# A change to a kernel

A Trainium2 kernel in Tile for eight cores. Each change is traced through the code before it is run; then its result is given, and at the end why.

## The inputs

From the reference program:

~~~python
kernel_name = 'mk_prb_d1_jaxref_r4_88d2cc'
~~~

The reference program's inputs, by name, type and shape, before any split over the cores:

~~~text
L0_attn_x: bfloat16 [16, 512, 256]
L0_attn_Wq: bfloat16 [256, 256]
L0_attn_Wk: bfloat16 [256, 256]
L0_attn_Wv: bfloat16 [256, 256]
L0_attn_Wo: bfloat16 [256, 256]
L0_attn_qn_w: bfloat16 [16]
L0_attn_kn_w: bfloat16 [16]
L0_ffn_centroids: bfloat16 [8, 256]
L0_ffn_ln_g: bfloat16 [256]
L0_ffn_ln_b: bfloat16 [256]
L0_ffn_w1: bfloat16 [8, 256, 1024]
L0_ffn_b1: bfloat16 [8, 1024]
L0_ffn_w2: bfloat16 [8, 1024, 256]
L0_ffn_b2: bfloat16 [8, 256]
~~~

## The kernel

This version passes the check below. Parts that the changes do not touch are left out, as marked.

~~~python
import numpy as np
from statistics import NormalDist
import concourse.bass as bass
import concourse.tile as tile
from concourse import mybir
F32 = mybir.dt.float32
BF16 = mybir.dt.bfloat16
I32 = mybir.dt.int32
ALU = mybir.AluOpType
ACT = mybir.ActivationFunctionType
AX = mybir.AxisListType
GROUPS = [list(range(8))]
SH8 = ("core_a", "core_b", "hbm")
ZS = 33.0
ROUNDS = 3
NS = 24
HALFWIN = 16.0
def input_shard_spec():
    return {
        "L0_ffn_w1": (SH8, None, None),
        "L0_ffn_b1": (SH8, None),
        "L0_ffn_w2": (SH8, None, None),
        "L0_ffn_b2": (SH8, None),
    }
class Plan:
    def __init__(self, nc, t0):
        self.names = {id(nc.vector): "V", id(nc.scalar): "S", id(nc.gpsimd): "G", id(nc.tensor): "T", id(nc.sync): "D"}
        self.t = dict.fromkeys("VSGTD", t0)
        self.acc = {}
        self.pools = {}
        self.order = {}
        self.live = {}
        self.done = set()
        self.lock = None
        self.table = None
    def can_alloc(self, tag):
        o, n = self.order.setdefault(tag, []), self.pools[tag][1]
        return len(o) < n or o[-n] not in self.live
    def alloc(self, tag, shape, dt, name):
        tile = self.pools[tag][0](shape, dt, name)
        o, n = self.order[tag], self.pools[tag][1]
        if len(o) >= n:
            self.acc[tile.tensor.name] = self.acc.get(o[-n], [])
        o.append(tile.tensor.name)
        self.live[tile.tensor.name] = tag
        return tile
    def free(self, tile):
        self.live.pop(tile.tensor.name)
    @staticmethod
    def span(ap):
        off = ap.offset
        if not isinstance(off, int):
            return 0, 1 << 30
        dims = [tuple(d) for d in ap.ap]
        inner = dims[1:]
        if dims[0][0] > 0:
            off %= dims[0][0]
        return off, off + sum(abs(s) * (n - 1) for s, n in inner if isinstance(s, int)) + 1
    def accesses(self, op):
        f, a, k = op
        res = []
        seq = [("out" if i == 0 else "in", v) for i, v in enumerate(a)] + list(k.items())
        for key, v in seq:
            if v is None:
                continue
            if hasattr(v, "ap") and hasattr(v, "axis"):
                v = v.ap
            if hasattr(v, "tensor") and hasattr(v, "ap"):
                lo, hi = self.span(v)
                res.append((v.tensor.name, lo, hi, key in ("out", "accum_out"), v))
        return res
    @staticmethod
    def size(ap):
        n = 1
        for _, c in list(ap.ap)[1:]:
            n *= c
        return n
    def cost(self, eng, op, acc):
        f, a, k = op
        name = f.__name__
        outs = [x[4] for x in acc if x[3]]
        n = max(self.size(x[4]) for x in acc)
        if eng == "D":
            return 0.06, 2.0
        if name == "indirect_dma_start":
            return 0.96, 2.2
        if eng == "T":
            n = self.size(outs[0])
            f32 = any(x[4].dtype == F32 for x in acc if not x[3])
            rows = list(acc[1][4].ap)[0][1]
            return 0.03 + n * 0.00083 * (4 if f32 and name == "matmul" else 1.5 if f32 else 1) * (0.5 if rows == 32 else 1), 0
        if eng == "S":
            c = 0.14 + 0.000746 * n
            fn = str(k["func"])
            tab = "g" if "elu" in fn else "e" if "Copy" not in fn else self.table
            if tab != self.table and self.table:
                c += 1.28
            return c, 0
        fast = all(x[4].dtype == BF16 and "PSUM" not in str(x[4].space) for x in acc if self.size(x[4]) > 8)
        if eng == "G":
            return 0.1 + n * 0.0011, 0
        if fast:
            return 0.07 + n * (0.0003 if name in ("tensor_scalar", "tensor_copy") else 0.00052), 0
        return 0.07 + n * 0.00104, 0
    def ready(self, eng, acc):
        t = 0.0
        for name, lo, hi, wr, _ in acc:
            for l, h, end, e, w in self.acc.get(name, ()):
                if (w or wr) and l < hi and lo < h:
                    t = max(t, end + (0.0 if e == eng == "T" else 0.13 if e == eng else 0.22))
        return t
    def issue(self, eng, op, acc, rdy):
        f, a, k = op
        c, lat = self.cost(eng, op, acc)
        s = max(self.t[eng], rdy)
        self.t[eng] = s + c
        if eng == "S":
            fn = str(k["func"])
            if "Copy" not in fn:
                self.table = "g" if "elu" in fn else "e"
        for name, lo, hi, wr, _ in acc:
            l = self.acc.get(name, [])
            if wr:
                l = [x for x in l if not (lo <= x[0] and x[1] <= hi)]
            if len(l) > 40:
                l = l[-40:]
            self.acc[name] = l + [(lo, hi, s + c + lat, eng, wr)]
        print("PL", eng, [x[0] for x in acc if x[3]][:1], round(s, 2), round(c, 2)); f(*a, **k)
        return s
    def handle(self, v):
        if v[0] == "mark":
            return True, None
        if v[0] == "wait":
            return v[1] in self.done, None
        if v[0] == "alloc":
            return (True, self.alloc(*v[1])) if self.can_alloc(v[1][0]) else (False, None)
# ... lines 137 to 142 left out
    def now(self, gen, marks=None):
        reply = None
        while True:
            try:
                v = gen.send(reply)
            except StopIteration:
                return
            reply = None
            if v[0] == "op":
                v[1][0](*v[1][1], **v[1][2])
            elif v[0] == "call":
                v[1]()
            else:
                ok, reply = self.handle(v)
                assert ok, v
                if v[0] == "mark" and marks is not None:
                    marks -= 1
                    if marks == 0:
                        return
    def run(self, seqs):
        heads = {}
        reply = {}
        seqs = {n: (g, b) for n, g, b in seqs}
        while seqs:
            best = None
            moved = True
            while moved:
                moved = False
                for n in list(seqs):
                    while n in seqs and (n not in heads or heads[n][0] not in ("op", "call")):
                        if n in heads:
                            ok, r = self.handle(heads[n])
                            if not ok:
                                break
                            reply[n] = r
                        moved = True
                        try:
                            v = seqs[n][0].send(reply.pop(n, None))
                        except StopIteration:
                            del seqs[n]
                            heads.pop(n, None)
                            break
                        if v[0] == "op":
                            acc = self.accesses(v[1])
                            eng = self.names[id(v[1][0].__self__)]
                            v = ("op", v[1], eng, acc)
                        heads[n] = v
            for n in seqs:
                v = heads[n]
                if v[0] == "op":
                    _, op, eng, acc = v
                    if eng == "S" and self.lock not in (None, n):
                        continue
                    rdy = self.ready(eng, acc)
                elif v[0] == "call":
                    eng, op, acc = v[2], v, [(x, 0, 1 << 30, False, None) for x in v[3]]
                    rdy = self.ready(eng, acc)
                else:
                    continue
                key = max(self.t[eng], rdy) - seqs[n][1]
                if best is None or key < best[0]:
                    best = (key, n, eng, op, acc, rdy)
            if best is None:
                if not seqs:
                    return
                raise RuntimeError("no sequence can go on: " + str({n: heads[n][:2] for n in seqs}))
            _, n, eng, op, acc, rdy = best
            if op[0] == "call":
                s = max(self.t[eng], rdy)
                self.t[eng] = s + op[5]
                for x in op[4]:
                    self.acc.setdefault(x, []).append((0, 1 << 30, s + op[6], eng, True))
                op[1]()
            else:
                self.issue(eng, op, acc, rdy)
            del heads[n]
def op(f, *a, **k):
    return "op", (f, a, k)
def call(f, eng, reads, writes, dur, lat):
    return "call", f, eng, reads, writes, dur, lat
MARK = ("mark",)
def wait(e):
    return "wait", e
def alloc(*a):
    return "alloc", a
def free(t):
    return "free", t
def kernel(tc, ins, outs):
    nc = tc.nc
    with nc.allow_non_contiguous_dma("small parameter loads"):
        _body(tc, nc, ins, outs)
def _body(tc, nc, ins, outs):
# ... lines 235 to 237 left out
    V, S, G, T = nc.vector, nc.scalar, nc.gpsimd, nc.tensor
# ... lines 239 to 251 left out
    def row(v):
        return np.broadcast_to(np.asarray(v, float).reshape(-1), (128, np.size(v)))
# ... lines 254 to 267 left out
    sc_all = nc.dram_tensor("sc_all", [8, 8, 1024], F32)
    h_all = nc.dram_tensor("h_all", [2, 8, 128, 1024], BF16)
    slot_d = nc.dram_tensor("slot_d", [8448, 1], I32)
    ktok_d = nc.dram_tensor("ktok_d", [8192, 8], F32)
    from contextlib import ExitStack
    with ExitStack() as es:
        P = es.enter_context(tc.sbuf_pool(name="P", bufs=1))
        W = es.enter_context(tc.sbuf_pool(name="W", bufs=2))
# ... lines 276 to 279 left out
        def ptile(shape, dt, name):
            return P.tile(shape, dt, name=name)
        def gps(shape, dt, name):
            return ps_g.tile(shape, dt, name=name, tag="g")
        def cps(shape, dt, name):
            return ps_c.tile(shape, dt, name=name, tag="c")
# ... lines 286 to 299 left out
        def C(n):
            return cst[:, offs[n][0]:offs[n][1]]
# ... lines 302 to 311 left out
        G.tensor_scalar(out=idb[:], in0=iod[:], scalar1=0.0, scalar2=None, op0=ALU.is_equal)
# ... lines 313 to 317 left out
        io256b = ptile([128, 256], BF16, "io256b")
        G.tensor_copy(out=io256b[:], in_=io256[:])
# ... lines 320 to 322 left out
        xnT = ptile([128, 8, 2, 128], BF16, "xnT")
# ... lines 324 to 328 left out
        key = ptile([128, 8, 8], F32, "key")
        kT = ptile([8, 1024], F32, "kT")
        RE = {mybir.EngineType.PE, mybir.EngineType.DVE, mybir.EngineType.Activation}
        def stats(h):
            js = slice(h * 4, h * 4 + 4)
            for j in range(h * 4, h * 4 + 4):
                yield op(V.bn_stats, out=st[:, j, :], in_=xo[:, j, :])
            for j in range(h * 4, h * 4 + 4):
                yield op(V.bn_aggr, out=mv[:, j, :], in_=st[:, j, :])
        def r12(h):
            js = slice(h * 4, h * 4 + 4)
            yield op(S.activation, out=rr[:, 2, js], in_=mv[:, js, 1], func=ACT.Ln, scale=1.0 + 1e-5, bias=eps10[:])
            yield op(S.activation, out=rr[:, 1, js], in_=rr[:, 2, js], func=ACT.Exp, scale=-0.5)
        def xnorm(b):
            for j in range(b * 4, b * 4 + 4):
                yield op(V.tensor_scalar, out=xn[:, j, :], in0=xo[:, j, :], scalar1=mean[:, j:j + 1], scalar2=rr[:, 0, j:j + 1], op0=ALU.subtract, op1=ALU.mult)
        def r1(h):
            js = slice(h * 4, h * 4 + 4)
            yield op(S.activation, out=rr[:, 3, js], in_=mv[:, js, 1], func=ACT.Ln, bias=eps5[:])
            yield op(S.activation, out=rr[:, 0, js], in_=rr[:, 3, js], func=ACT.Exp, scale=-0.5)
        def aps_(shape, dt, name):
            return ps_s.tile(shape, dt, name=name, tag="sp")
        WT = {}
        def wtr(n):
            WT[n] = ptile([128, 2, 256], BF16, "T" + n)
            wps = yield alloc("g", [128, 2, 256], BF16, "wps")
            for a in range(2):
                for k in range(2):
                    yield op(T.transpose, wps[:, k, a * 128:(a + 1) * 128], wraw[n][:, a, k * 128:(k + 1) * 128], idb[:])
            yield op(V.tensor_copy, out=WT[n][:], in_=wps[:])
            yield free(wps)
        qkf = ptile([128, 2], F32, "qkf")
        qw = ptile([128, 1], F32, "qw")
        mq = ptile([128, 2], F32, "mq")
        hsel = ptile([128, 32], BF16, "hsel")
        hexp = ptile([128, 128], BF16, "hexp")
        qh = ptile([128, 2, 1024], BF16, "qh")
        kh = ptile([128, 2, 2, 1024], BF16, "kh")
        R = {}
        def prologue(b):
            bs = slice(b * 512, b * 512 + 512)
            def evac(out, in_):
                if b == 0:
                    return op(S.activation, out=out, in_=in_, func=ACT.Copy)
                else:
                    return op(V.tensor_copy, out=out, in_=in_)
            xps = yield alloc("s", [128, 4, 2, 128], BF16, "xps2")
            for j in range(4):
                for k in range(2):
                    yield op(T.transpose, xps[:, j, k, :], xn[:, b * 4 + j, k * 128:(k + 1) * 128], idb[:])
            yield evac(xnT[:, b * 4:b * 4 + 4], xps[:])
            yield free(xps)
            plan.done.add(("xnT", b))
            yield MARK
            if b == 1:
                yield wait(("qk", 0))
            qk = W.tile([128, 4, 512], BF16, name="qk", bufs=1)
            sq = W.tile([128, 4, 512], BF16, name="sq", tag="sqrs", bufs=1)
            for ni, n in enumerate(["Wk", "Wq"]):
                qps = yield alloc("s", [128, 2, 512], F32, "qps")
                for dt in range(2):
                    for k in range(2):
                        yield op(T.matmul, qps[:, dt, :], lhsT=WT[n][:, k, dt * 128:(dt + 1) * 128], rhs=xnT[:, b * 4:b * 4 + 4, k, :], start=(k == 0), stop=(k == 1))
                yield evac(qk[:, ni * 2:ni * 2 + 2, :], qps[:])
                yield free(qps)
                yield op(V.tensor_tensor, out=sq[:, ni * 2:ni * 2 + 2, :], in0=qk[:, ni * 2:ni * 2 + 2, :], in1=qk[:, ni * 2:ni * 2 + 2, :], op=ALU.mult)
                yield MARK
            msp = yield alloc("g", [128, 512], F32, "msp")
            for i in range(4):
                yield op(T.matmul, msp[32 * i:32 * i + 32, :], lhsT=hsel[:], rhs=sq[:, i, :], start=True, stop=True)
            rl = W.tile([128, 512], F32, name="rl", bufs=1)
            yield op(S.activation, out=rl[:], in_=msp[:], func=ACT.Ln, bias=epsr[:])
            yield free(msp)
            rsq = W.tile([128, 512], BF16, name="rsq", bufs=1)
            yield op(S.activation, out=rsq[:], in_=rl[:], func=ACT.Exp, scale=-0.5)
            yield MARK
            rs = W.tile([128, 4, 512], BF16, name="rs", tag="sqrs", bufs=1)
            for ni in range(2):
                rp = yield alloc("s", [128, 2, 512], F32, "rp")
                for dt in range(2):
                    i = ni * 2 + dt
                    yield op(T.matmul, rp[:, dt, :], lhsT=hexp[32 * i:32 * i + 32, :], rhs=rsq[32 * i:32 * i + 32, :], start=True, stop=True)
                yield evac(rs[:, ni * 2:ni * 2 + 2, :], rp[:])
                yield free(rp)
                if ni == 0:
                    kn = qk[:, 0:2, :]
                    yield op(V.tensor_tensor, out=kn, in0=kn, in1=rs[:, 0:2, :], op=ALU.mult)
                    yield op(V.tensor_scalar, out=kh[:, :, 0, bs], in0=kn, scalar1=mq[:, 0:1], scalar2=None, op0=ALU.mult)
                else:
                    yield op(V.tensor_tensor, out=qh[:, :, bs], in0=qk[:, 2:4, :], in1=rs[:, 2:4, :], op=ALU.mult)
                yield MARK
            yield op(V.tensor_scalar, out=kh[:, :, 1, bs], in0=kn, scalar1=mq[:, 1:2], scalar2=None, op0=ALU.mult)
            plan.done.add(("qk", b))
        def values(b):
            yield wait(("xnT", b))
            for j in range(b * 4, b * 4 + 4, 2):
                vps = yield alloc("g", [128, 2, 256], F32, "vps")
                for i in range(2):
                    for k in range(2):
                        yield op(T.matmul, vps[:, i, :], lhsT=xnT[:, j + i, k, :], rhs=WT["Wv"][:, k, :], start=(k == 0), stop=(k == 1))
                yield op(V.tensor_copy, out=va[:, j:j + 2, :, 0:16], in_=vps[:].rearrange("p j (h d) -> p j h d", d=16))
                yield free(vps)
            plan.done.add(("v", b))
        ons = {}
        probs = {}
        def exponentials(units):
            for b, dt, pr in units:
                yield wait(("qk", b))
                for gg in range(2):
                    probs[b, dt, pr, gg] = []
                    for kt in range(4):
                        sp = yield alloc("s", [128, 2, 512], F32, "sp")
                        for g2 in range(2):
                            g = gg * 2 + g2
                            yield op(T.matmul, sp[:, g2, :], lhsT=kh[32 * g:32 * g + 32, dt, pr, b * 512 + kt * 128:b * 512 + (kt + 1) * 128], rhs=qh[32 * g:32 * g + 32, dt, b * 512:b * 512 + 512], start=True, stop=True)
                        pt = yield alloc("pt", [128, 2, 512], BF16, "pt")
                        yield op(S.activation, out=pt[:], in_=sp[:], func=ACT.Exp)
                        yield free(sp)
                        probs[b, dt, pr, gg].append(pt)
                    plan.done.add(("pt", b, dt, pr, gg))
        def averages(units):
            for b, dt, pr in units:
                yield wait(("v", b))
                if b not in ons:
                    ons[b] = W.tile([128, 4, 256], BF16, name="on")
                for gg in range(2):
                    yield wait(("pt", b, dt, pr, gg))
                    if gg == 0:
                        oacc = yield alloc("o", [128, 4, 4, 17], F32, "oacc")
                    pts = probs[b, dt, pr, gg]
                    for g in (2 * gg, 2 * gg + 1):
                        hd = dt * 8 + 2 * g + pr
                        for qt in range(4):
                            for kt in range(4):
                                yield op(T.matmul, oacc[:, qt, g, :], lhsT=pts[kt][:, g % 2, qt * 128:(qt + 1) * 128], rhs=va[:, b * 4 + kt, hd, :], start=(kt == 0), stop=(kt == 3))
                    for pt in pts:
                        yield free(pt)
                rc = W.tile([128, 4, 4], F32, name="rc")
                yield op(V.reciprocal, out=rc[:], in_=oacc[:, :, :, 16])
                yield op(V.tensor_tensor, out=ons[b][:].rearrange("p q (d g r e) -> p q d g r e", d=2, g=4, r=2)[:, :, dt, :, pr, :], in0=oacc[:, :, :, 0:16], in1=rc[:].unsqueeze(3).to_broadcast([128, 4, 4, 16]), op=ALU.mult)
                yield free(oacc)
                if (dt, pr) == (1, 1):
                    plan.done.add(("on", b))
        def epilogue(b):
            yield wait(("on", b))
            yield wait("xx")
            for qt in range(4):
                j = b * 4 + qt
                tps = yield alloc("g", [128, 2, 128], BF16, "tps")
                for k in range(2):
                    yield op(T.transpose, tps[:, k, :], ons[b][:, qt, k * 128:(k + 1) * 128], idb[:])
                oT = W.tile([128, 2, 128], BF16, name="oT")
                yield op(V.tensor_copy, out=oT[:], in_=tps[:])
                yield free(tps)
                aps = yield alloc("g", [128, 256], F32, "aps")
                for k in range(2):
                    yield op(T.matmul, aps[:], lhsT=oT[:, k, :], rhs=WT["Wo"][:, k, :], start=(k == 0), stop=(k == 1))
                yield op(V.tensor_tensor, out=xx[:, j, :], in0=aps[:], in1=xx[:, j, :], op=ALU.add)
                yield free(aps)
                yield MARK
            plan.done.add(("ep", b))
        trib = ptile([128, 128], BF16, "trib")
        G.tensor_copy(out=trib[:], in_=C("tri"))
# ... lines 492 to 499 left out
        nc.sync.dma_start(out=b1[:], in_=ins["L0_ffn_b1"][0, :].rearrange("(k p) -> p k", p=128))
        b2 = ptile([128, 256], BF16, "b2")
        nc.sync.dma_start(out=b2[:], in_=ins["L0_ffn_b2"][0, :].partition_broadcast(128))
        w1 = ptile([128, 2, 1024], BF16, "w1")
        nc.sync.dma_start(out=w1[:], in_=ins["L0_ffn_w1"][0, :, :].rearrange("(k p) f -> p k f", p=128))
        w2 = ptile([128, 8, 256], BF16, "w2")
        nc.sync.dma_start(out=w2[:], in_=ins["L0_ffn_w2"][0, :, :].rearrange("(k p) f -> p k f", p=128))
        tie_t = ptile([128, 2, 256], F32, "tie_t")
        nc.sync.dma_start(out=tie_t[:].rearrange("p a b -> p (a b)"), in_=tie_d[:, :])
        G.tensor_copy(out=hsel[:], in_=C("hsel"))
        G.tensor_copy(out=hexp[:], in_=C("hexp"))
        xx = ptile([128, 8, 256], F32, "xx")
        K = ptile([128, 8, 64], F32, "K")
        plan = Plan(nc, 25.5)
        plan.pools = {"g": (gps, 2), "c": (cps, 1), "s": (aps_, 2), "o": (lambda s, d, n: ps_o.tile(s, d, name=n), 1), "pt": (lambda s, d, n: W.tile(s, d, name=n, bufs=10), 10)}
        D = ptile([128, 16, 64], F32, "D")
# ... lines 516 to 523 left out
        G.tensor_copy(out=th0[:], in_=C("th0"))
# ... lines 525 to 530 left out
        G.tensor_copy(out=pl[:, :, 0], in_=C("cols")[:, 2:3].to_broadcast([128, 8]))
# ... lines 532 to 535 left out
        G.tensor_copy(out=lngf[:], in_=lng[:])
        G.tensor_copy(out=lnbf[:], in_=lnb[:])
        G.tensor_copy(out=b1f[:], in_=b1[:])
# ... lines 539 to 543 left out
        hinT = ptile([128, 2, 8, 128], BF16, "hinT")
        hT = ptile([128, 8, 1024], BF16, "hT")
        hrow = ptile([128, 8, 256], BF16, "hrow")
        ids = {}
        vp = V.partition_id()
        def gather(i0, i1):
            for i in range(i0, i1):
                yield op(G.indirect_dma_start, out=xg[:, i, :], out_offset=None, in_=x2, in_offset=bass.IndirectOffsetOnAxis(ap=ids[i], axis=0))
# ... lines 552 to 554 left out
        def select():
            th = th0
            for rnd in range(ROUNDS):
                cnt = cnts[rnd]
                prev = D[:, 0, :]
                for e in range(7):
                    al = W.tile([128, 64], F32, name="al", bufs=3)
                    yield op(V.scalar_tensor_tensor, out=al[:], in0=K[:, e, :], scalar=th[:, e:e + 1], in1=prev, op0=ALU.is_lt, op1=ALU.mult, accum_out=cnt[:, e + 1:e + 2])
                    prev = al[:]
                sc2 = W.tile([128, 2, 7], F32, name="sc2")
# ... lines 565 to 571 left out
                if rnd < ROUNDS - 1:
                    th = W.tile([128, 7], F32, name="th")
# ... lines 574 to 584 left out
            rows = ptile([128, 8], F32, "rows")
# ... lines 586 to 588 left out
            yield op(T.matmul, offp[:, 0:8], lhsT=C("tri"), rhs=rows[:], start=True, stop=True)
            yield op(T.matmul, offp[:, 8:16], lhsT=C("ones"), rhs=rows[:], start=True, stop=True)
            offs_t = ptile([128, 16], F32, "offs_t")
            yield op(V.tensor_copy, out=offs_t[:], in_=offp[:, 0:16])
            R["offs_t"] = offs_t
            plan.done.add("offs")
            oo = ptile([128, 2], F32, "oo")
            yield op(V.tensor_scalar, out=oo[:, 0:1], in0=offs_t[:, bass.ds(vp, 1)], scalar1=-2048.0, scalar2=None, op0=ALU.add)
            yield op(V.tensor_tensor, out=own[:], in0=own[:], in1=C("c64"), op=ALU.mult)
            mo = ptile([128, NS], F32, "mo")
            for k in range(NS // 8):
                yield op(V.max, out=mo[:, 8 * k:8 * k + 8], in_=own[:])
                if k < NS // 8 - 1:
                    own2 = W.tile([128, 64], F32, name="own2")
                    yield op(V.match_replace, out=own2[:], in_to_replace=mo[:, 8 * k:8 * k + 8], in_values=own[:], imm_value=0.0)
                    own = own2
            vo = ptile([128, NS], F32, "vo")
            yield op(V.tensor_scalar, out=vo[:], in0=mo[:], scalar1=0.5, scalar2=None, op0=ALU.is_ge)
            osc = ptile([128, NS], F32, "osc")
            yield op(V.scalar_tensor_tensor, out=osc[:], in0=C("ions"), scalar=oo[:, 0:1], in1=vo[:], op0=ALU.add, op1=ALU.mult)
            posi = ptile([128, NS], I32, "posi")
            yield op(V.tensor_scalar, out=posi[:], in0=osc[:], scalar1=2048.0, scalar2=None, op0=ALU.add)
            yield op(V.tensor_scalar, out=posi[:], in0=posi[:], scalar1=127, scalar2=None, op0=ALU.bitwise_and)
            lof = ptile([128, NS], F32, "lof")
            yield op(V.tensor_scalar, out=lof[:], in0=posi[:], scalar1=1.0, scalar2=None, op0=ALU.add)
            hif = ptile([128, NS], F32, "hif")
            yield op(V.scalar_tensor_tensor, out=hif[:], in0=osc[:], scalar=2049.0, in1=lof[:], op0=ALU.add, op1=ALU.subtract)
            co = ptile([128, NS], F32, "co")
            yield op(V.tensor_scalar, out=co[:], in0=mo[:], scalar1=-1.0, scalar2=64.0, op0=ALU.mult, op1=ALU.add)
            oh8 = ptile([128, NS, 8], BF16, "oh8")
            yield op(V.tensor_tensor, out=oh8[:], in0=hif[:].unsqueeze(2).to_broadcast([128, NS, 8]), in1=C("iota8h").unsqueeze(1).to_broadcast([128, NS, 8]), op=ALU.is_equal)
            rhs = ptile([128, NS, 16], BF16, "rhs")
            yield op(V.tensor_scalar, out=rhs[:, :, 0:8], in0=oh8[:], scalar1=C("cols")[:, 2:3], scalar2=None, op0=ALU.mult)
            yield op(V.tensor_tensor, out=rhs[:, :, 8:16], in0=oh8[:], in1=co[:].unsqueeze(2).to_broadcast([128, NS, 8]), op=ALU.mult)
            ohl = ptile([128, NS, 128], BF16, "ohl")
            for c in range(NS):
                yield op(V.tensor_scalar, out=ohl[:, c, :], in0=io256b[:, 0:128], scalar1=lof[:, c:c + 1], scalar2=None, op0=ALU.is_equal)
            yield MARK
            lp = yield alloc("g", [128, 16], F32, "lp")
            for c in range(NS):
                yield op(T.matmul, lp[:], lhsT=ohl[:, c, :], rhs=rhs[:, c, :], start=(c == 0), stop=(c == NS - 1))
            lps = ptile([128, 16], F32, "lps")
            yield op(V.tensor_copy, out=lps[:], in_=lp[:])
            yield free(lp)
            tokf = ptile([128, 8], F32, "tokf")
            yield op(V.scalar_tensor_tensor, out=tokf[:], in0=lps[:, 0:8], scalar=64.0, in1=lps[:, 8:16], op0=ALU.mult, op1=ALU.add)
            toki = ptile([128, 7], I32, "toki")
            yield op(V.tensor_copy, out=toki[:], in_=tokf[:, 0:7])
            ids.update({i: toki[:, i:i + 1] for i in range(7)})
            yield from gather(0, 4)
            plan.done.add("x03")
            U = ptile([128, 7, 64], F32, "U")
            yield op(V.tensor_tensor, out=U[:], in0=D[:, 1:14:2, :], in1=D[:, 2:15:2, :], op=ALU.subtract)
# ... lines 642 to 645 left out
            m8 = ptile([128, 8], F32, "m8")
            yield op(V.max, out=m8[:], in_=amb[:])
            val8 = ptile([128, 8], F32, "val8")
            yield op(V.tensor_scalar, out=val8[:], in0=m8[:], scalar1=0.5, scalar2=0.0, op0=ALU.is_ge, op1=ALU.add, accum_out=namb[:])
            yield MARK
            yield op(T.matmul, offp[:, 16:17], lhsT=C("tri"), rhs=namb[:], start=True, stop=True)
            dv = ptile([128, 8], F32, "dv")
            yield op(V.tensor_copy, out=namb[:], in_=offp[:, 16:17])
# ... lines 654 to 657 left out
            for i in range(8):
                yield op(V.tensor_scalar, out=OHc[:, i, :], in0=io256b[:], scalar1=dv[:, i:i + 1], scalar2=None, op0=ALU.is_equal)
            yield MARK
            pcp = yield alloc("c", [128, 2, 3], F32, "pcp")
# ... lines 662 to 685 left out
        def resolve():
# ... lines 687 to 691 left out
            for e in range(7):
# ... lines 693 to 696 left out
                GT = W.tile([128, 2, 256], BF16, name="GT", bufs=3)
# ... lines 698 to 724 left out
            for t in range(2):
                oh7 = W.tile([128, 128], BF16, name="oh7")
# ... lines 727 to 744 left out
        def rows_definite():
            yield wait("offs")
            offs_t = R["offs_t"]
            M = ptile([128, 8, 64], F32, "M")
# ... lines 749 to 770 left out
        def rows_candidates():
            yield wait("rd")
            yield wait("x7")
            offs_t, pre, sel, cdi = (R[n] for n in ("offs_t", "pre", "sel", "cdi"))
            bc = ptile([128, 8], F32, "bc")
# ... lines 776 to 788 left out
        def prep(i0, i1):
            n = i1 - i0
            yield wait({0: "x03", 4: "x46", 7: "x7"}[i0])
            for i in range(i0, i1):
                yield op(V.bn_stats, out=st2[:, i, :], in_=xg[:, i, :])
                yield op(V.bn_aggr, out=mv2[:, i, :], in_=st2[:, i, :])
            vv = rr2[:, 1, i0:i1]
            yield op(V.tensor_scalar, out=vv, in0=mv2[:, i0:i1, 1], scalar1=1.0 + 1e-5, scalar2=1e-10, op0=ALU.mult, op1=ALU.add)
            yi = W.tile([128, 4], I32, name="yi")
            yield op(V.tensor_scalar, out=yi[:, 0:n], in0=vv.bitcast(I32), scalar1=1, scalar2=None, op0=ALU.logical_shift_right)
            yield op(V.tensor_scalar, out=yi[:, 0:n], in0=yi[:, 0:n], scalar1=-1.0, scalar2=float(0x5F3759DF), op0=ALU.mult, op1=ALU.add)
            y = yi[:].bitcast(F32)[:, 0:n]
            for step in range(3):
                yt = W.tile([128, 4], F32, name="yt")
# ... lines 803 to 805 left out
                y2 = rr2[:, 0, i0:i1] if step == 2 else W.tile([128, 4], F32, name="y2")[:, 0:n]
                yield op(V.tensor_tensor, out=y2, in0=yt[:, 0:n], in1=y, op=ALU.mult)
                y = y2
            for i in range(i0, i1):
                yield op(V.tensor_scalar, out=hn[:, i, :], in0=xg[:, i, :], scalar1=mv2[:, i, 0:1], scalar2=rr2[:, 0, i:i + 1], op0=ALU.subtract, op1=ALU.mult)
            yield MARK
            for k in range(2):
                hps = yield alloc("g", [128, n, 128], BF16, "hps")
                for i in range(i0, i1):
                    yield op(T.transpose, hps[:, i - i0, :], hn[:, i, k * 128:(k + 1) * 128], idb[:])
                yield op(V.tensor_scalar, out=hinT[:, k, i0:i1], in0=hps[:], scalar1=lngf[:, k:k + 1], scalar2=lnbf[:, k:k + 1], op0=ALU.mult, op1=ALU.add)
                yield free(hps)
            plan.done.add(("in", i0))
        def ffn1(i0, i1):
            yield wait(("in", i0))
            for f in range(8):
                fps = yield alloc("g", [128, (i1 - i0) * 128], F32, "fps")
                for k in range(2):
                    yield op(T.matmul, fps[:], lhsT=w1[:, k, f * 128:(f + 1) * 128], rhs=hinT[:, k, i0:i1, :].rearrange("p a b -> p (a b)"), start=(k == 0), stop=(k == 1))
                yield op(S.activation, out=hT[:, f, i0 * 128:i1 * 128], in_=fps[:], func=ACT.Gelu_apprx_tanh, bias=b1f[:, f:f + 1])
                yield free(fps)
            plan.done.add(("hT", i0))
        def ffn2(i0, i1):
            yield wait(("hT", i0))
            for i in range(i0, i1):
                ops = yield alloc("g", [128, 256], F32, "ops")
                for f in range(8):
                    yield op(T.matmul, ops[:], lhsT=hT[:, f, i * 128:(i + 1) * 128], rhs=w2[:, f, :], start=(f == 0), stop=(f == 7))
                yield op(V.tensor_tensor, out=hrow[:, i, :], in0=ops[:], in1=b2[:], op=ALU.add)
                yield free(ops)
        def ret(t):
            with tc.collective(replica_groups=GROUPS, shared_outs=[h_all[t]], sems=1) as cc:
                (recv,) = cc.sems
                inc = cc.remote_dma_broadcast_einops(h_all[t], hrow[:, t * 4:t * 4 + 4, :].rearrange("p j d -> p (j d)"), remote_sem=recv, repeat="R p f -> S R p f")
                cc.wait_inc(recv, inc, acquire=[h_all[t]])
        def start():
            cg = ptile([8, 256], F32, "cg")
            csum = ptile([8, 2], F32, "csum")
            yield op(V.scalar_tensor_tensor, out=cg[:], in0=cen[:], scalar=1.0, in1=g8[:], op0=ALU.mult, op1=ALU.mult, accum_out=csum[:, 0:1])
            yield op(V.tensor_scalar, out=csum[:, 0:1], in0=csum[:, 0:1], scalar1=-1.0 / 256, scalar2=None, op0=ALU.mult)
            yield op(V.tensor_scalar, out=cg[:], in0=cg[:], scalar1=csum[:, 0:1], scalar2=None, op0=ALU.add)
            c3 = ptile([8, 3, 256], BF16, "c3")
# ... lines 848 to 860 left out
            yield op(V.tensor_scalar, out=qw[:], in0=qkf[:, 0:1], scalar1=qkf[:, 1:2], scalar2=0.25, op0=ALU.mult, op1=ALU.mult)
            yield op(V.tensor_scalar, out=mq[:], in0=C("cols")[:, 0:2], scalar1=qw[:], scalar2=None, op0=ALU.mult)
            yield from stats(1)
            yield from r12(0)
            yield from r12(1)
            for h in range(2):
                xps = yield alloc("g", [128, 4, 2, 128], BF16, "xps")
                for j in range(4):
                    for k in range(2):
# ... lines 870 to 904 left out
        def share_keys():
            with tc.collective(replica_groups=GROUPS, shared_outs=[sc_all[:, :, :]], sems=1) as cc:
                (recv,) = cc.sems
                inc = cc.remote_dma_broadcast_einops(sc_all[:, :, :], kT[:], remote_sem=recv, repeat="R p f -> S R p f")
                cc.wait_inc(recv, inc, acquire=[sc_all[:, :, :]])
            for r in range(8):
                eng = nc.sync
                eng.dma_start(out=K[r * 16:(r + 1) * 16], in_=sc_all[r].rearrange("e (n c) -> n e c", c=64))
# ... lines 913 to 916 left out
        def share_out(b):
            with tc.collective(replica_groups=GROUPS, shared_outs=[every[b][:]], sems=1) as cc:
                (recv,) = cc.sems
                inc = cc.remote_dma_broadcast_einops(every[b][:], fo[:, b * 4:b * 4 + 4, :].rearrange("p j d -> p (j d)"), remote_sem=recv, repeat="R p f -> S p R f")
                cc.wait_inc(recv, inc, acquire=[every[b][:]])
        def finish():
            yield wait("ridx")
            yield wait("ret")
            ridx = R["ridx"]
            for b in range(2):
                for j in range(b * 4, b * 4 + 4):
                    yield op(G.indirect_dma_start, out=hb[:, j, :], out_offset=None, in_=h_all[:, :, :, :].rearrange("g r p (j d) -> (g r p j) d", d=256), in_offset=bass.IndirectOffsetOnAxis(ap=ridx[:, j:j + 1], axis=0))
            for b in range(2):
                yield wait(("ep", b))
                for j in range(b * 4, b * 4 + 4):
                    yield op(V.tensor_tensor, out=fo[:, j, :], in0=xx[:, j, :], in1=hb[:, j, :], op=ALU.add)
                yield call(lambda: share_out(b), "G", [fo.tensor.name], [every[b].tensor.name], 1.0, 6.0)
                for hh in range(4):
                    yield op(nc.sync.dma_start, out=o2[b][:, hh * 2:hh * 2 + 2], in_=every[b][:, hh * 2:hh * 2 + 2, :])
        def first_inputs():
            yield from rest0
        def candidate_rows():
            ka = ptile([128, 64, 8], F32, "ka")
            yield op(G.tensor_copy, out=ka[:], in_=K[:].rearrange("p e c -> p c e"))
            yield op(nc.sync.dma_start, out=ktok_d[:, :].rearrange("(p c) e -> p c e", p=128), in_=ka[:])
            plan.done.add("ktok")
        def second_inputs():
            yield from r1(1)
            yield from xnorm(1)
            plan.done.add("xn1")
            yield from prologue(1)
        def value_tiles():
            yield from wtr("Wv")
            yield from values(0)
            yield from values(1)
            yield from wtr("Wo")
        def sums():
            yield wait("xn1")
            for j in range(8):
                yield op(G.tensor_tensor, out=xx[:, j, :], in0=xn[:, j, :], in1=xo[:, j, :], op=ALU.add)
            plan.done.add("xx")
        def choice():
            yield from select()
            yield from resolve()
        def rows():
            yield from rows_definite()
            yield from rows_candidates()
            plan.done.add("ridx")
        def experts_in():
            for i0, i1 in ((0, 4), (4, 7), (7, 8)):
                yield from prep(i0, i1)
        def experts():
            yield wait(("in", 7))
            yield "lock", "experts"
            for i0, i1 in ((0, 4), (4, 7), (7, 8)):
                yield from ffn1(i0, i1)
            yield "lock", None
        def experts_out():
            for i0, i1 in ((0, 4), (4, 7), (7, 8)):
                yield from ffn2(i0, i1)
                if i0 == 0:
                    yield call(lambda: ret(0), "G", [hrow.tensor.name], ["h_all"], 1.0, 8.0)
            yield call(lambda: ret(1), "G", [hrow.tensor.name], ["h_all"], 1.0, 8.0)
            plan.done.add("ret")
        units = [(b, dt, pr) for b in range(2) for dt in range(2) for pr in range(2)]
        with tc.manual_schedule(engines={mybir.EngineType.PE, mybir.EngineType.DVE, mybir.EngineType.Activation}):
            s0 = start()
            plan.now(s0, 1)
            plan.now(stats(0))
            plan.now(r1(0))
            plan.now(xnorm(0))
            plan.now(wtr("Wk"))
            plan.now(wtr("Wq"))
            rest0 = prologue(0)
            plan.now(rest0, 1)
            plan.now(s0, 1)
            plan.now(rest0, 1)
            plan.now(s0, 1)
            plan.now(rest0, 1)
            plan.now(s0, 1)
            plan.acc[K.tensor.name] = [(0, 1 << 30, 33.0, "D", True)]
            plan.run([("choice", choice(), 0.3), ("first", first_inputs(), 0.3), ("exp", exponentials(units), 0.2), ("avg", averages(units), 0.0),
                      ("second", second_inputs(), 0.1), ("values", value_tiles(), 0.05), ("sums", sums(), -0.2), ("ktok", candidate_rows(), 0.0),
                      ("rows", rows(), 0.0), ("in", experts_in(), 0.2), ("experts", experts(), 0.4), ("out", experts_out(), 0.3),
                      ("ep0", epilogue(0), 0.0), ("ep1", epilogue(1), 0.1), ("finish", finish(), 0.1)])
~~~

## The check

Each version is built for the chip and then run in the instruction-level simulator with its race detector on. The run must end, and the outputs must be finite and agree with the reference within bounds. A version can fail by a data race, a semaphore race, a deadlock, NaN or inf, wrong values, a read of memory that it has not written, or a refusal by the build. The simulator fills memory that was never written with NaN and refuses most reads of bytes that still belong to an earlier tile. Tile gives a tile its slot at its first write; tiles of one tag take their slots in the order in which the code first writes them, while other ready work may be reordered; a deadlock over slots is found when the kernel is built. The race detector takes semaphore waits and drains, with what follows from them, as order. Queue order serves between TensorE's matmuls and transposes, except in the row-tile case below; on another engine it does not order a compute instruction's write after an earlier compute instruction's read, whatever the distance. It also counts as data races, when nothing orders them, two engines on one PSUM bank and 32-partition quadrant, reads included; two matmuls from different row tiles of one tiling mode into one bank and quadrant; and two Pool instructions in which different Q7 cores both read or both write the same 16 partitions, the cores being counted from each operand's start partition. A wait on an engine's compute instruction covers its earlier compute instructions. Most reads of SBUF or PSUM bytes last written under another tensor's name are refused, padding included.

## Change 1, to the kernel above

~~~diff
--- before.py
+++ after.py
@@ -88,6 +88,8 @@
             n = self.size(outs[0])
             f32 = any(x[4].dtype == F32 for x in acc if not x[3])
             rows = list(acc[1][4].ap)[0][1]
+            if n >= 256 and not f32 and any(x[0].startswith(("hinT", "hT")) for x in acc):
+                return 0.02 + n * 0.0005, 0
             return 0.03 + n * 0.00083 * (4 if f32 and name == "matmul" else 1.5 if f32 else 1) * (0.5 if rows == 32 else 1), 0
         if eng == "S":
             c = 0.14 + 0.000746 * n
@@ -98,7 +100,9 @@
             return c, 0
         fast = all(x[4].dtype == BF16 and "PSUM" not in str(x[4].space) for x in acc if self.size(x[4]) > 8)
         if eng == "G":
-            return 0.1 + n * 0.0011, 0
+            return 0.1 + n * (0.0022 if name == "tensor_tensor" else 0.0018), 0
+        if name == "scalar_tensor_tensor":
+            return 0.135 + n * 0.00104, 0
         if fast:
             return 0.07 + n * (0.0003 if name in ("tensor_scalar", "tensor_copy") else 0.00052), 0
         return 0.07 + n * 0.00104, 0
@@ -372,26 +376,38 @@
                     return op(S.activation, out=out, in_=in_, func=ACT.Copy)
                 else:
                     return op(V.tensor_copy, out=out, in_=in_)
-            xps = yield alloc("s", [128, 4, 2, 128], BF16, "xps2")
+            if b == 0:
+                xps = yield alloc("s", [128, 4, 2, 128], BF16, "xps2")
+            else:
+                xps = yield alloc("g", [128, 4, 2, 128], BF16, "xps2")
             for j in range(4):
                 for k in range(2):
                     yield op(T.transpose, xps[:, j, k, :], xn[:, b * 4 + j, k * 128:(k + 1) * 128], idb[:])
             yield evac(xnT[:, b * 4:b * 4 + 4], xps[:])
+            plan.done.add(("xnT", b))
             yield free(xps)
-            plan.done.add(("xnT", b))
             yield MARK
             if b == 1:
                 yield wait(("qk", 0))
             qk = W.tile([128, 4, 512], BF16, name="qk", bufs=1)
-            sq = W.tile([128, 4, 512], BF16, name="sq", tag="sqrs", bufs=1)
+            sq = W.tile([128, 4, 512], BF16, name="sq", bufs=1)
+            m = 2 if b == 0 else 1
             for ni, n in enumerate(["Wk", "Wq"]):
-                qps = yield alloc("s", [128, 2, 512], F32, "qps")
-                for dt in range(2):
-                    for k in range(2):
-                        yield op(T.matmul, qps[:, dt, :], lhsT=WT[n][:, k, dt * 128:(dt + 1) * 128], rhs=xnT[:, b * 4:b * 4 + 4, k, :], start=(k == 0), stop=(k == 1))
-                yield evac(qk[:, ni * 2:ni * 2 + 2, :], qps[:])
-                yield free(qps)
-                yield op(V.tensor_tensor, out=sq[:, ni * 2:ni * 2 + 2, :], in0=qk[:, ni * 2:ni * 2 + 2, :], in1=qk[:, ni * 2:ni * 2 + 2, :], op=ALU.mult)
+                for d0 in range(0, 2, m):
+                    i0 = ni * 2 + d0
+                    if b == 0:
+                        qps = yield alloc("s", [128, 2, 512], F32, "qps")
+                    else:
+                        qps = yield alloc("g", [128, 1, 512], F32, "qps")
+                    for dt in range(d0, d0 + m):
+                        for k in range(2):
+                            yield op(T.matmul, qps[:, dt - d0, :], lhsT=WT[n][:, k, dt * 128:(dt + 1) * 128], rhs=xnT[:, b * 4:b * 4 + 4, k, :], start=(k == 0), stop=(k == 1))
+                    yield evac(qk[:, i0:i0 + m, :], qps[:])
+                    yield free(qps)
+                if b == 0:
+                    yield op(V.tensor_tensor, out=sq[:, ni * 2:ni * 2 + 2, :], in0=qk[:, ni * 2:ni * 2 + 2, :], in1=qk[:, ni * 2:ni * 2 + 2, :], op=ALU.mult)
+                else:
+                    yield op(G.tensor_tensor, out=sq[:, ni * 2:ni * 2 + 2, :], in0=qk[:, ni * 2:ni * 2 + 2, :], in1=qk[:, ni * 2:ni * 2 + 2, :], op=ALU.mult)
                 yield MARK
             msp = yield alloc("g", [128, 512], F32, "msp")
             for i in range(4):
@@ -402,22 +418,31 @@
             rsq = W.tile([128, 512], BF16, name="rsq", bufs=1)
             yield op(S.activation, out=rsq[:], in_=rl[:], func=ACT.Exp, scale=-0.5)
             yield MARK
-            rs = W.tile([128, 4, 512], BF16, name="rs", tag="sqrs", bufs=1)
+            kn = qk[:, 0:2, :]
             for ni in range(2):
-                rp = yield alloc("s", [128, 2, 512], F32, "rp")
-                for dt in range(2):
-                    i = ni * 2 + dt
-                    yield op(T.matmul, rp[:, dt, :], lhsT=hexp[32 * i:32 * i + 32, :], rhs=rsq[32 * i:32 * i + 32, :], start=True, stop=True)
-                yield evac(rs[:, ni * 2:ni * 2 + 2, :], rp[:])
-                yield free(rp)
-                if ni == 0:
-                    kn = qk[:, 0:2, :]
-                    yield op(V.tensor_tensor, out=kn, in0=kn, in1=rs[:, 0:2, :], op=ALU.mult)
+                for d0 in range(0, 2, m):
+                    i0 = ni * 2 + d0
+                    if b == 0:
+                        rp = yield alloc("s", [128, 2, 512], F32, "rp")
+                    else:
+                        rp = yield alloc("g", [128, 1, 512], F32, "rp")
+                    for dt in range(d0, d0 + m):
+                        i = ni * 2 + dt
+                        yield op(T.matmul, rp[:, dt - d0, :], lhsT=hexp[32 * i:32 * i + 32, :], rhs=rsq[32 * i:32 * i + 32, :], start=True, stop=True)
+                    if ni == 0:
+                        yield op(V.tensor_tensor, out=qk[:, i0:i0 + m, :], in0=qk[:, i0:i0 + m, :], in1=rp[:], op=ALU.mult)
+                    else:
+                        yield op(V.tensor_tensor, out=qh[:, d0:d0 + m, bs], in0=qk[:, i0:i0 + m, :], in1=rp[:], op=ALU.mult)
+                    yield free(rp)
+                if ni == 0 and b == 0:
                     yield op(V.tensor_scalar, out=kh[:, :, 0, bs], in0=kn, scalar1=mq[:, 0:1], scalar2=None, op0=ALU.mult)
-                else:
-                    yield op(V.tensor_tensor, out=qh[:, :, bs], in0=qk[:, 2:4, :], in1=rs[:, 2:4, :], op=ALU.mult)
+                if ni == 0 and b == 1:
+                    yield op(G.tensor_scalar, out=kh[:, :, 0, bs], in0=kn, scalar1=mq[:, 0:1], scalar2=None, op0=ALU.mult)
                 yield MARK
-            yield op(V.tensor_scalar, out=kh[:, :, 1, bs], in0=kn, scalar1=mq[:, 1:2], scalar2=None, op0=ALU.mult)
+            if b == 0:
+                yield op(V.tensor_scalar, out=kh[:, :, 1, bs], in0=kn, scalar1=mq[:, 1:2], scalar2=None, op0=ALU.mult)
+            else:
+                yield op(G.tensor_scalar, out=kh[:, :, 1, bs], in0=kn, scalar1=mq[:, 1:2], scalar2=None, op0=ALU.mult)
             plan.done.add(("qk", b))
         def values(b):
             yield wait(("xnT", b))
@@ -621,8 +646,10 @@
             yield op(V.tensor_scalar, out=rhs[:, :, 0:8], in0=oh8[:], scalar1=C("cols")[:, 2:3], scalar2=None, op0=ALU.mult)
             yield op(V.tensor_tensor, out=rhs[:, :, 8:16], in0=oh8[:], in1=co[:].unsqueeze(2).to_broadcast([128, NS, 8]), op=ALU.mult)
             ohl = ptile([128, NS, 128], BF16, "ohl")
-            for c in range(NS):
-                yield op(V.tensor_scalar, out=ohl[:, c, :], in0=io256b[:, 0:128], scalar1=lof[:, c:c + 1], scalar2=None, op0=ALU.is_equal)
+            lob = ptile([128, NS], BF16, "lob")
+            yield op(V.tensor_copy, out=lob[:], in_=lof[:])
+            for c in range(0, NS, NS // 2):
+                yield op(V.tensor_tensor, out=ohl[:, c:c + NS // 2, :], in0=io256b[:, 0:128].unsqueeze(1).to_broadcast([128, NS // 2, 128]), in1=lob[:, c:c + NS // 2].unsqueeze(2).to_broadcast([128, NS // 2, 128]), op=ALU.is_equal)
             yield MARK
             lp = yield alloc("g", [128, 16], F32, "lp")
             for c in range(NS):
@@ -827,12 +854,12 @@
             plan.done.add(("hT", i0))
         def ffn2(i0, i1):
             yield wait(("hT", i0))
+            ops = yield alloc("c", [128, 2, 256], F32, "ops")
             for i in range(i0, i1):
-                ops = yield alloc("g", [128, 256], F32, "ops")
                 for f in range(8):
-                    yield op(T.matmul, ops[:], lhsT=hT[:, f, i * 128:(i + 1) * 128], rhs=w2[:, f, :], start=(f == 0), stop=(f == 7))
-                yield op(V.tensor_tensor, out=hrow[:, i, :], in0=ops[:], in1=b2[:], op=ALU.add)
-                yield free(ops)
+                    yield op(T.matmul, ops[:, i % 2, :], lhsT=hT[:, f, i * 128:(i + 1) * 128], rhs=w2[:, f, :], start=(f == 0), stop=(f == 7))
+                yield op(V.tensor_tensor, out=hrow[:, i, :], in0=ops[:, i % 2, :], in1=b2[:], op=ALU.add)
+            yield free(ops)
         def ret(t):
             with tc.collective(replica_groups=GROUPS, shared_outs=[h_all[t]], sems=1) as cc:
                 (recv,) = cc.sems
@@ -995,7 +1022,7 @@
             plan.now(rest0, 1)
             plan.now(s0, 1)
             plan.acc[K.tensor.name] = [(0, 1 << 30, 33.0, "D", True)]
-            plan.run([("choice", choice(), 0.3), ("first", first_inputs(), 0.3), ("exp", exponentials(units), 0.2), ("avg", averages(units), 0.0),
-                      ("second", second_inputs(), 0.1), ("values", value_tiles(), 0.05), ("sums", sums(), -0.2), ("ktok", candidate_rows(), 0.0),
-                      ("rows", rows(), 0.0), ("in", experts_in(), 0.2), ("experts", experts(), 0.4), ("out", experts_out(), 0.3),
-                      ("ep0", epilogue(0), 0.0), ("ep1", epilogue(1), 0.1), ("finish", finish(), 0.1)])
+            plan.run([("choice", choice(), 0.4), ("first", first_inputs(), 0.4), ("exp", exponentials(units), 0.3), ("avg", averages(units), 0.3),
+                      ("second", second_inputs(), 0.1), ("values", value_tiles(), 0.15), ("sums", sums(), -0.3), ("ktok", candidate_rows(), 0.0),
+                      ("rows", rows(), 0.0), ("in", experts_in(), 0.1), ("experts", experts(), 0.5), ("out", experts_out(), 0.4),
+                      ("ep0", epilogue(0), 0.0), ("ep1", epilogue(1), 0.2), ("finish", finish(), 0.1)])
~~~

### Trace

1. The diff, in order.
 - `cost`: new constants for TensorE operations on `hinT`/`hT`, for GpSimd and for `scalar_tensor_tensor`. This touches only the planner's clock.
 - `prologue`: for b=1, `xps2`, `qps` and `rp` move from tag "s" (two banks per tile) to tag "g" (one bank). `done.add(("xnT", b))` comes before the free.
 - `prologue`: `sq` gets its own tag, `rs` is removed, and `rp` is read directly from PSUM by VectorE. For b=1, the square and the two `kh` scalings move to GpSimd.
 - `select`: a new tile `lob` (24 bf16), and `ohl` is built by two broadcast `tensor_tensor` instead of 24 `tensor_scalar`.
 - `ffn2`: `ops` moves from "g" [128,256] per row block to one "c" [128,2,256] per call, indexed by `i % 2`.
 - `plan.run`: new biases.
 - Left out, wholly or partly: `handle`, `prep`, `resolve`, `rows_candidates`, `rows_definite`, `select`, `start`.

2. Cost. `x[0].startswith(("hinT", "hT"))` takes a string and a tuple of strings, and `x[0]` is a tensor name. `n` is set from `outs[0]`. If the names carry a prefix, the branch is simply not taken. Nothing in it can raise or change an operand. A changed cost alters the emission order, so the waits must hold under any order; steps 8 and 9 take that up.

3. PSUM sizes in `prologue(1)`. `xps2` is 4·2·128·2 = 2048 bytes, one bank. `qps` and `rp` are [128,1,512] F32 = 2048 bytes, one bank. The "g" tag already held one-bank tiles (`msp` is [128,512] F32), so no slot grows. Tag "s" keeps [128,2,512] F32 for b=0.

4. Indices in `prologue`. For b=0, m=2, `range(0, 2, 2)` gives d0=0 and i0 = 0 then 2; dt=0,1 write `rp[:, 0]` and `rp[:, 1]`.
 For b=1, m=1 and d0=0,1. With ni=0, i0=0,1; with ni=1, i0=2,3. `rp[:, dt - d0, :]` is always index 0, and `hexp[32 * i...]` uses i=0,1,2,3.
 The shapes agree: `qk[:, i0:i0 + m, :]` is [128,m,512], as are `rp[:]` and `qh[:, d0:d0 + m, bs]`. The `kh` scaling for ni=0 stands after the d0 loop, so both halves of `kn` are multiplied by then. No index leaves its tile.

5. Could `rp` matmuls from different row tiles meet in one bank and quadrant? The operands start at partition 32·i, so each i is its own row tile. For b=0, dt=0 and dt=1 write different 2 KiB banks. For b=1 each i has its own "g" tile. With two slots, a later one reuses a slot only after the earlier tile's reader, VectorE's `tensor_tensor`, has released it; the matmul waits for that reader, which itself waited for the earlier matmul. The one-matmul groups have `start=True`. Closed by `yield free(rp)` and Tile's slot release.

6. Operand legality. `V.tensor_tensor(... in0=qk..., in1=rp[:])` has one PSUM input; the Trainium skill's PSUM page limits a VectorE instruction to one such tensor input, so this is within it. The output is bf16 in SBUF, not a narrow write to PSUM.
 GpSimd's three new operations take `qk`, `sq`, `kh` and `mq`, all from `W.tile` or `ptile`, hence SBUF. GpSimd's lack of PSUM access is not met: the evacuations and the `rp` reads remain on VectorE. All operands start at partition 0, so Q7 core k meets only its own 16 partitions in each.
 The in-place `qk` update has identical input and output patterns, element by element.

7. Ordering around `qk`, `sq` and `kh` for b=1. GpSimd reads `qk` for the square, then VectorE overwrites `qk`, then GpSimd reads `kn`. Is the write after the GpSimd read ordered? Tile records accesses per tile and inserts the semaphores across engines; the data chain sq → `msp` → `rl` → `rsq` → `rp` also orders it. TensorE reads `kh` only after `wait(("qk", b))`, which is emission order, and Tile's read-after-write dependency adds the semaphore.
 Reuse of the single `qk` and `sq` slots: `yield wait(("qk", 0))` makes every b=0 access be emitted before b=1's first write. GpSimd is not manually scheduled, so Tile may reorder it, but the dependencies stay. This closes.

8. Tag "g" under heavier use. A cycle needs a sequence that holds a slot while waiting for something else. In `prologue(1)` each of `xps2`, `qps` and `rp` is allocated, used by operations and freed with no wait between. `msp` is held until ScalarE's `Ln`, and ScalarE can be locked by "experts". Then "second" holds one slot while `ffn1` needs "g" too: there are two slots, "second" holds at most one, and of the other users `vps`, `tps`, `aps`, `hps`, `wps` and `lp` drain on VectorE without the lock. `ffn1` proceeds, and the lock is released by `yield "lock", None`, if "second" has freed `msp` before "experts" takes the lock, since `can_alloc` asks only whether `o[-n]` is live; that is likely, for the lock waits for `("in", 7)`. Then no cycle.
 Since an alloc succeeds only when `o[-n] not in self.live`, every access of the displaced tile is already emitted, so the manual engine orders agree with the slots.

9. Tag "c", one slot. `ops` needs the preceding "c" tile freed. `pcp` comes from `select`; its free is not printed, and whether `resolve` or `rows_candidates` take "c" is not printed. `ffn2(0, 4)` waits for `("hT", 0)`, which follows `wait(("in", 7))`, and that `prep` waits for "x7", late in the choice. During the hold of `ops` there are only matmuls and adds, so it cannot block for ever; a holder from another sequence would have to wait on `ffn2` for a cycle, and none is shown. The sum of banks is unchanged because [128,2,256] F32 is 2048 bytes.

10. `ops` inside one bank. Trips: i=0 → half 0, i=1 → half 1, i=2 → half 0, i=3 → half 1; second call i=4,5,6 → 0,1,0; third call i=7 → half 1 only. The read is always `ops[:, i % 2, :]` just written, so the unwritten half 0 of the last call is never read.
 Does `start=True` for i=1 hurt half 0? It clears bits across the bank, not data, and the i=0 group has already had f=7 in program order, so nothing is left to accumulate.
 Does TensorE writing half 1 while VectorE reads half 0 collide? It would be a bank conflict if only bytes were compared. Tile tracks overlap by bank and serializes two engines on one bank within a tensor, so the first matmul for i=1 waits for the add of i=0. That costs time and is correct.

11. `lob` and `ohl`. `lof` is (posi & 127) + 1, from 1 to 128; bf16 holds every integer to 256 exactly, so the copy loses nothing and equality with `io256b[:, 0:128]` gives the same one-hot. The c trips are 0 and 12, writing `ohl[:, 0:12]` and `ohl[:, 12:24]`: all 24. The left operand repeats along dimension 1 and the right along dimension 2, both [128,12,128]. `lob` is written by the preceding `tensor_copy`. The two SBUF inputs start in the same quadrant, which the VectorE page requires for safety.

12. SBUF. `sq` keeps 4·512·2 = 4096 bytes in one slot; the old shared tag held the same 4096 for `sq` and `rs`. Only `lob` adds 48 bytes before padding. The total cannot be formed from the printed lines.

13. Numerics and biases. Without `rs`, the scale is read from `rp` in F32 instead of from a bf16 copy, so the error does not grow. Different biases change the emission order only; `oT` and `on` have two slots, and each epilogue reads its `oT` before writing its next one.

14. Weighing. No certain fault appears. The riskiest new access is the matmul into the second half of `ops` while VectorE reads the first, which closes on Tile's bank-level dependency within one tensor. Behind it stands the single "c" slot, whose earlier users are partly unseen. The forecast is a pass.

Verdict before the run: it passes the check (chance of passing: 80 in 100).

### Result

The version read memory that it had not written, or went out of bounds.

~~~text
concourse.bass_interp.WorkerFailure: Worker process crashed during simulation: 1 (exit code 1), 2 (exit code 1), 3 (exit code 1), 4 (exit code 1), 5 (exit code 1), 6 (exit code 1), 7 (exit code 1), 8 (exit code 1)
Worker 1 raised RuntimeError: Attempt to read data for sbuf tensor TWo_1068 (id: 174) accessed memory that's uninitialized
(The other workers' errors are in this exception's `raised`, and on stderr.)
~~~

## Trying a fix

All eight workers crashed; the one quoted, worker 1, read the SBUF tensor TWo_1068, the tile that `ptile` names "T" + "Wo" in `wtr`, where its bytes were never written. `value_tiles` builds it last, and `WT["Wo"]` exists before the "g" slot, the four transposes and VectorE's copy are emitted. `epilogue` waits only for `("on", b)` and "xx", which imply finished `values(b)`, not that copy. `Plan.ready` finds no earlier write in `acc`, so the `aps` matmul can be emitted first; Tile then sees a read before its write. The change's moves to "g", costs and biases expose this missing event. A repair must put the copy's emission before the `aps` matmuls of either epilogue. An event waited for before `tps` is allocated does this without holding a slot. The other printed users of `WT` are ordered already: "Wk" and "Wq" by `plan.now`, "Wv" by its own sequence.

~~~diff
--- before.py
+++ after.py
@@ -498,4 +498,5 @@
             yield wait(("on", b))
             yield wait("xx")
+            yield wait("Wo")
             for qt in range(4):
                 j = b * 4 + qt
@@ -978,4 +979,5 @@
             yield from values(1)
             yield from wtr("Wo")
+            plan.done.add("Wo")
         def sums():
             yield wait("xn1")
~~~

The event is set only after the copy into `WT["Wo"]` has been emitted, so both epilogues read a written tile and Tile adds the semaphore. No tile or byte is added. `value_tiles` never waits for an epilogue, and an epilogue waits while holding no slot, so no cycle arises. The remaining risk is a changed emission order that meets a left-out line, or a second early read that this crash hid. A pass is likely. Chance of passing: 85 in 100.

The patched version passed the check.

The pass confirms that the missing event was the fault shown, and no second one appeared; the patched version was not run on a chip. It cures the fault and keeps every line of the change. It orders slightly more than the read needs: the first `tps` transposes and the `oT` copy, which do not read `WT["Wo"]`, are now emitted after "Wo" too. Which of the moves, costs or biases exposed the gap was not tested.

## Why change 1 failed

Operations are traced in the order in which `plan.run` emits them, so Tile's read-after-write dependency exists only where the write was emitted first. Before the change, only the planned order, not an event, protected the read in `epilogue`. A chip would be harmed too: with the read emitted first, nothing in the program orders the matmul after the copy, and Tile can only make the copy wait for the matmul, which then multiplies by whatever bytes SBUF holds there.

The trace in hindsight. Step 13 went wrong: "Different biases change the emission order only; `oT` and `on` have two slots". It took emission order for harmless. Step 2 promised that "the waits must hold under any order", but no step listed the waits of `epilogue` against its reads: `ons[b]` is covered by `("on", b)` and `xx` by `"xx"`, while `WT["Wo"]` had no event. The exact order could not be computed from the printed lines, but the missing `wait` could be read from them.

Step 8's look at the other "g" users concerned slots alone. Step 14 named the `ops` bank and the single "c" slot of steps 9 and 10 as the risks, and neither failed in the patched version, which keeps both. Its forecast of a pass was false, and it did not list the unguarded read of `WT["Wo"]` among the risks, though `epilogue` and `value_tiles` are printed.

To carry over. When a change alters the costs, biases or pool tags of a planner that fixes emission order, check for each tile read in one sequence and written in another that something other than the planned order puts the write's emission before the read's: a `wait` on an event set after the write, a chain of such waits, or a `plan.now` that emits the write before `plan.run` starts.
